# A change to a kernel

A Trainium2 kernel in raw Bass. Each change is traced through the code before it is run; then its result is given, and at the end why.

## The inputs

From the reference program:

~~~python
kernel_name = 'mk_vit_tower_cls_d1_tok_img768_r4_34872f'
~~~

The reference program's inputs, by name, type and shape:

~~~text
x: float32 [32, 3, 84, 84]
cls_tok: float32 [1, 1, 192]
L0_tok_conv_w: float32 [192, 3, 16, 16]
L0_tok_conv_b: float32 [192]
L0_tok_pos_table: float32 [1024, 192]
L0_attn_in_proj_w: float32 [16, 768, 192]
L0_attn_conv_w: float32 [16, 384, 1, 4]
L0_attn_conv_b: float32 [16, 384]
L0_attn_x_proj_w: float32 [16, 80, 384]
L0_attn_dt_proj_w: float32 [16, 384, 48]
L0_attn_dt_proj_b: float32 [16, 384]
L0_attn_A_log: float32 [16, 384, 16]
L0_attn_D: float32 [16, 384]
L0_attn_out_proj_w: float32 [16, 192, 384]
L0_attn_norm_w: float32 [16, 192]
L0_attn_final_norm_w: float32 [192]
L0_ffn_gate_w: float32 [8, 192]
L0_ffn_w13: float32 [8, 1024, 192]
L0_ffn_w2: float32 [8, 192, 512]
L0_ffn_norm_w: float32 [8, 192]
~~~

## The kernel

This version passes the check below. Parts that the changes do not touch are left out, as marked.

~~~python
import concourse.bass as bass
from concourse import mybir
from contextlib import ExitStack
NB, SEQ, D = 32, 26, 192
NTOK = NB * SEQ
TT = 104
NT = NTOK // TT
HB = NB // 2
HT = HB * SEQ
HNT = HT // TT
KP, KC = 128, 6
DC, DP = 2, 96
NL, I, NS, R, K = 16, 384, 16, 48, 4
IC = I // 128
XR = 96
BC0, NBC = 64, 2 * NS
UNITS = NS * IC
TPAD = K - 1 + SEQ
# ... lines 19 to 30 stand in the diff
ACT = mybir.ActivationFunctionType
AX = mybir.AxisListType
def embed_program(nc, a, h0, xres, eps5):
    with ExitStack() as ctx:
        def sb(name, shape, dt=fp32):
            return ctx.enter_context(nc.sbuf_tensor(name, shape, dt))
        def sem(name):
            return ctx.enter_context(nc.semaphore(name))
# ... lines 39 to 46 left out
        patch_in = [sem(f"patch_in{i}") for i in range(KC)]
        w_in, b_in = sem("w_in"), sem("b_in")
        eps_set = sem("eps_set")
        bias_ready, emb_ready, emb_taken = sem("bias_ready"), sem("emb_ready"), sem("emb_taken")
        stat_ready, mv_ready, ln_ready, rstd_ready, x_ready = (
            sem("stat_ready"), sem("mv_ready"), sem("ln_ready"), sem("rstd_ready"), sem("x_ready"))
        with nc.Block() as block:
            @block.sync
            def _(sp):
                sp.dma_start(wconv[:], a["wconv"]).then_inc(w_in, 16)
                for c in range(KC):
                    sp.dma_start(patches[:, c, :], a["patches"][:, c, :]).then_inc(patch_in[c], 16)
                sp.dma_start(posb[:], a["posb"]).then_inc(b_in, 16)
                sp.dma_start(cbias[:], a["cbias"]).then_inc(b_in, 16)
            @block.tensor
            def _(pe):
# ... lines 63 to 65 left out
                for j in range(NT):
                    if j >= 2:
                        pe.wait_ge(emb_taken, j - 1)
                    for c in range(KC):
                        mm = nc.tensor.matmul(ps[j % 2][:TT, :D], patches[:, c, j * TT:(j + 1) * TT],
# ... lines 71 to 73 left out
            def _(dve):
# ... lines 75 to 87 left out
                for j in range(NT):
                    nc.vector.tensor_scalar(xres[:, j, :], h0[:, j, :], mv[:, j, 0:1], rstd[:, j:j + 1],
                                            ALU.subtract, ALU.mult).then_inc(x_ready, 1)
            @block.scalar
            def _(act):
# ... lines 93 to 95 left out
                nc.scalar.activation(rstd[:], mv[:, :, 1], ACT.Ln, bias=eps5[:TT, 0:1]).then_inc(ln_ready, 1)
                act.wait_ge(ln_ready, 1)
                nc.scalar.activation(rstd[:], rstd[:], ACT.Exp, scale=-0.5).then_inc(rstd_ready, 1)
def mamba_program(nc, a, xres, eps5, ident):
    with ExitStack() as ctx:
        def sb(name, shape, dt=fp32):
            return ctx.enter_context(nc.sbuf_tensor(name, shape, dt))
        def sem(name):
            return ctx.enter_context(nc.semaphore(name))
        win = sb("win", [DP, DC, 2 * I])
        nw = sb("nw", [DP, DC])
        chan = sb("chan", [128, IC, K + 2])
        cdiag = sb("cdiag", [128, IC, K, 128])
        wxp = sb("wxp", [128, IC, XR])
        wdt = sb("wdt", [R, I])
        wout = sb("wout", [128, IC, D])
        dskip = sb("dskip", [128, IC])
# ... lines 113 to 119 stand in the diff
        rrms = sb("rrms", [TT, HNT])
        xn = sb("xn", [TT, HNT, D])
        hT = sb("hT", [DP, DC, HT])
        upad = sb("upad", [128, IC, HB, TPAD])
        uc = sb("uc", [128, IC, HT])
        zraw = sb("zraw", [128, IC, HT])
# ... lines 126 to 134 stand in the diff
        dt = [sb(f"dt{h}", [128, IC, HT]) for h in range(2)]
        dtu = [sb(f"dtu{h}", [128, IC, HT]) for h in range(2)]
        parts = [sb(f"parts{h}", [XR, HT], bf16) for h in range(2)]
# ... lines 138 to 156 stand in the diff
        sums_copied, y_ready = sem("sums_copied"), sem("y_ready")
# ... lines 158 to 172 stand in the diff
                def load_pre(l):
                    for dst, src in ((win, "win"), (nw, "nw"), (chan, "chan"), (wxp, "wxp"), (wdt, "wdt")):
                        s = a[src]
                        sp.dma_start(dst[:], s[bass.ds(l, 1)].rearrange(
                            "o p a b -> p (o a) b" if len(s.shape) == 4 else "o p a -> p (o a)")
                        ).then_inc(pre_in, 16)
                def load_post(l):
                    sp.dma_start(wout[:], a["wout"][bass.ds(l, 1)].rearrange("o p a b -> p (o a) b")
                                 ).then_inc(post_in, 16)
                    sp.dma_start(dskip[:], a["dskip"][bass.ds(l, 1)].rearrange("o p a -> p (o a)")
                                 ).then_inc(post_in, 16)
                def load_alog(l):
                    sp.dma_start(alog[:], a["alog"][bass.ds(l, 1)].rearrange("o p a -> p (o a)")
# ... lines 186 to 197 stand in the diff
                load_alog(0)
                load_post(0)
                layer(0, True, False)
                with sp.Fori(1, NL - 1) as l:
                    layer(l, False, False)
                layer(NL - 1, False, True)
# ... lines 204 to 240 stand in the diff
                for slot in range(UNITS):
                    pre(0, slot, 0)
                for h in range(2):
                    step(0, h, h == 0, False)
                with pool.Fori(1, NL - 1) as l:
                    for h in range(2):
                        step(l, h, False, False)
                for h in range(2):
# ... lines 249 to 262 stand in the diff
                            nc.scalar.activation(sq[:], xres[:, o * HNT + j, :], ACT.Square,
                                                 accum_out=ssq[:, j:j + 1]).then_inc(sq_done, 1)
                            act.wait_ge(sq_done, p * HNT + j + 1)
                        nc.scalar.activation(rrms[:], ssq[:], ACT.Ln, bias=eps5[:TT, 0:1], scale=1.0 / D
                                             ).then_inc(rms_ln, 1)
                        act.wait_ge(rms_ln, p + 1)
# ... lines 269 to 339 stand in the diff
                            act.wait_ge(exp_done, k * UNITS)
                        nc.scalar.activation(nega[:], alog[:], ACT.Exp).then_inc(nega_exp, 1)
                        act.wait_ge(nega_exp, l + 1)
                        nc.scalar.mul(nega[:], nega[:], -1.0).then_inc(nega_ready, 1)
# ... lines 344 to 365 stand in the diff
                    for h in range(2):
# ... lines 367 to 373 stand in the diff
                    if slot == 11:
                        dve.wait_ge(rms_ready, p + 1)
# ... lines 376 to 477 stand in the diff
                for h in range(2):
                    step(0, h, h == 0, False)
                with dve.Fori(1, NL - 1) as l:
                    for h in range(2):
                        step(l, h, False, False)
                for h in range(2):
                    step(NL - 1, h, False, h == 1)
                for i in range(IC):
                    finish_y(2 * NL, 1, i, NL * 32)
                for i in range(2):
# ... lines 488 to 593 stand in the diff
                for slot in range(UNITS):
                    pre(0, slot, 0, IC * K)
# ... lines 596 to 606 left out
def gating_program(nc, a, h0, xres, eps5, ident, xl, zT, cw, cws):
    with ExitStack() as ctx:
        def sb(name, shape, dt=fp32):
            return ctx.enter_context(nc.sbuf_tensor(name, shape, dt))
        def sem(name):
            return ctx.enter_context(nc.semaphore(name))
# ... lines 613 to 630 left out
        pb = [ctx.enter_context(nc.psum_tensor(f"pg{i}", [128, 512], fp32)) for i in range(6)]
# ... lines 632 to 642 left out
        with nc.Block() as block:
# ... lines 644 to 682 left out
            def _(pe):
                def transposes(src, ready, full, copied):
                    for b in range(2 * DC):
# ... lines 686 to 689 left out
                        for jj in range(HNT):
                            mm = nc.tensor.transpose(pb[b][:DP, jj * TT:(jj + 1) * TT],
# ... lines 692 to 767 left out
        def sb(name, shape, dt=fp32):
            return ctx.enter_context(nc.sbuf_tensor(name, shape, dt))
        def sem(name):
            return ctx.enter_context(nc.semaphore(name))
# ... lines 772 to 778 left out
        pb = [ctx.enter_context(nc.psum_tensor(f"px{i}", [128, 512], fp32)) for i in range(8)]
# ... lines 780 to 884 left out
def build(nc, a, out):
    with ExitStack() as ctx:
        def sb(name, shape):
            return ctx.enter_context(nc.sbuf_tensor(name, shape, fp32))
# ... lines 889 to 891 left out
        ident = sb("ident", [128, 128])
# ... lines 893 to 904 left out
def kernel(**inputs):
# ... lines 906 to 910 left out
    rows = lambda t, p: t.reshape(t.shape[0], t.shape[1] // p, p, *t.shape[2:]).swapaxes(1, 2)
# ... lines 912 to 924 left out
    wxp = np.zeros((NL, I, XR), np.float32)
    wxp[:, :, :R] = xp[:, :, :R]
    wxp[:, :, BC0:] = xp[:, :, R:]
    chan = np.concatenate([f("L0_attn_conv_w").reshape(NL, I, K), f("L0_attn_conv_b")[:, :, None],
                           f("L0_attn_dt_proj_b")[:, :, None]], 2)
    ident = np.eye(128, dtype=np.float32)
    arrays = {
# ... lines 932 to 934 left out
        "ident": ident, "id3": np.tile(np.eye(NBC, dtype=np.float32), (3, 1)),
# ... lines 936 to 948 left out
    maps, a = {}, {}
# ... lines 950 to 955 stand in the diff
    return r.results[0]["out_0"]
~~~

## The check

Each version is built for the chip and then run in the instruction-level simulator with its race detector on. The run must end, and the outputs must be finite and agree with the reference within bounds. A version can fail by a data race, a semaphore race, a deadlock, NaN or inf, wrong values, a read of memory that it has not written, or a refusal by the build. The simulator fills memory that was never written with NaN and refuses most reads of bytes that still belong to an earlier tile.

## Change 1, to the kernel above

~~~diff
--- before.py
+++ after.py
@@ -19,12 +19,12 @@
 E, FF, CAP = 8, 512, 260
 FC = FF // 128
 LN_SLACK = 1.3e-7
-R_DBU, R_H, R_HC, R_DA = 6, 3, 4, 2
-NPRE = 31
-NPOST = 2 + IC
+R_DBU, R_H, R_HC = 4, 2, 2
+R_DA = 2
+NQ, QS = 4, NS // 4
+J_TR, J_U, J_CONV, J_XP, J_DT, J_Z, NPRE = 0, 2, 5, 8, 9, 12, 15
+O_Y, O_OUT, NPOST = 0, 3, 5
 NSH = NPRE + NPOST
-O_Y, O_OUT = 0, IC
-J_TR, J_U, J_Z0, J_CONV, J_Z1, J_XP, J_DT, J_B = 0, 2, 5, 6, 9, 11, 12, 15
 fp32 = mybir.dt.float32
 bf16 = mybir.dt.bfloat16
 ALU = mybir.AluOpType
@@ -113,7 +113,7 @@
         alog = sb("alog", [128, IC * NS])
         nega = sb("nega", [128, IC * NS])
         id3 = sb("id3", [XR, NBC])
-        sel = sb("sel", [XR, NBC, 128], bf16)
+        sel = sb("sel", [XR, NS, 128], bf16)
         one, third = sb("one", [128, 1]), sb("third", [128, 1])
         sq = sb("sq", [TT, D])
         ssq = sb("ssq", [TT, HNT])
@@ -126,9 +126,9 @@
         gA = sb("gA", [128, IC, HT])
         gB = sb("gB", [128, IC, HT])
         gC = sb("gC", [128, IC, HT])
-        gD = sb("gD", [128, IC, HT])
         gZ = sb("gZ", [128, IC, HT])
         dtr = sb("dtr", [R, HT])
+        brow = sb("brow", [NS, HT])
         resid = sb("resid", [XR, HT])
         u = [sb(f"u{h}", [128, IC, HT]) for h in range(2)]
         zs = [sb(f"zs{h}", [128, IC, HT]) for h in range(2)]
@@ -138,19 +138,19 @@
         sums = sb("sums", [TT, IC, HNT * 128])
         y = sb("y", [128, IC, HT])
         ball = sb("ball", [128, NS, HT])
-        dbu = sb("dbu", [128, R_DBU, HT])
-        hst = sb("hst", [128, R_H, HT])
-        hc = sb("hc", [128, R_HC, HT])
+        dbu = sb("dbu", [128, R_DBU, IC, HT])
+        hst = sb("hst", [128, R_H, IC, HT])
+        hc = sb("hc", [128, R_HC, IC, HT])
         pb = [ctx.enter_context(nc.psum_tensor(f"pm{i}", [128, 512], fp32)) for i in range(8)]
         yacc = pb[0:3]
-        cbank = pb[3:5]
-        dab = pb[5:7]
-        shared = pb[7]
+        cbank = pb[3]
+        dab = pb[4:6]
+        shared = pb[6:8]
         zeroed = sem("zeroed")
         pre_in, post_in, alog_in, id3_in = sem("pre_in"), sem("post_in"), sem("alog_in"), sem("id3_in")
         sel_ready, nega_exp, nega_ready = sem("sel_ready"), sem("nega_exp"), sem("nega_ready")
         diag_ready = sem("diag_ready")
-        sh_full, sh_free = sem("sh_full"), sem("sh_free")
+        sh_full, sh_free = sem("sh_full"), [sem("sh_free0"), sem("sh_free1")]
         exp_done, m1_done, scan_done, c_ready, m2_done, reduce_done = (
             sem("exp_done"), sem("m1_done"), sem("scan_done"), sem("c_ready"), sem("m2_done"),
             sem("reduce_done"))
@@ -158,15 +158,26 @@
         sq_done, rms_ln, rms_ready, xn_ready = sem("sq_done"), sem("rms_ln"), sem("rms_ready"), sem("xn_ready")
         uclamp, uexp, uln, usig, u_ready = sem("uclamp"), sem("uexp"), sem("uln"), sem("usig"), sem("u_ready")
         zclamp, zexp, zln, zsig, z_ready = sem("zclamp"), sem("zexp"), sem("zln"), sem("zsig"), sem("z_ready")
-        bc_hi, bc_r1, bc_mid, parts_ready = sem("bc_hi"), sem("bc_r1"), sem("bc_mid"), sem("parts_ready")
+        bc_hi, bc_mid, parts_ready = sem("bc_hi"), sem("bc_mid"), sem("parts_ready")
+        b_saved = sem("b_saved")
+        b_in = [sem(f"b_in{q}") for q in range(NQ)]
         dclamp, dexp, dln, dpoly = sem("dclamp"), sem("dexp"), sem("dln"), sem("dpoly")
         dpoly4, dpoly3 = sem("dpoly4"), sem("dpoly3")
         dt_ready, dtu_ready = sem("dt_ready"), sem("dtu_ready")
-        CREDIT = 6
+        CREDIT = R_DBU * IC
+        def first_of(x):
+            return isinstance(x, int) and x == 0
         def pre_tile(p, j):
-            return j if isinstance(p, int) and p == 0 else p * NSH - NPOST + j
+            if first_of(p):
+                return j % 2, j // 2, j
+            return (j - NPOST) % 2, p * (NSH // 2) + (j - NPOST) // 2, p * NSH + (j - NPOST)
         def post_tile(k, i):
-            return k * NSH - NPOST + (0 if isinstance(k, int) and k == 2 * NL else NPRE) + i
+            i = i - NPOST + (0 if isinstance(k, int) and k == 2 * NL else NPRE)
+            return i % 2, k * (NSH // 2) + i // 2, k * NSH + i
+        def wait_full(engine, tile):
+            engine.wait_ge(sh_full, tile[2] + 1)
+        def wait_taken(engine, tile):
+            engine.wait_ge(sh_free[tile[0]], tile[1] + 1)
         with nc.Block() as block:
             @block.sync
             def _(sp):
@@ -186,12 +197,13 @@
                                  ).then_inc(alog_in, 16)
                 def layer(l, first, last):
                     if not first:
-                        sp.wait_ge(sh_full, post_tile(2 * l, O_OUT + 1) + 1)
+                        sp.wait_ge(sh_full, post_tile(2 * l, O_OUT + 1)[2] + 1)
                         load_post(l)
                     if not last:
                         sp.wait_ge(nega_ready, l + 1)
                         load_alog(l + 1)
-                        sp.wait_ge(sh_free, pre_tile(2 * l + 1, J_DT + IC - 1) + 1)
+                    if not last:
+                        wait_taken(sp, pre_tile(l * 2 + 1, J_Z + IC - 1))
                         load_pre(l + 1)
                 sp.dma_start(id3[:], a["id3"]).then_inc(id3_in, 16)
                 load_pre(0)
@@ -204,37 +216,42 @@
             @block.gpsimd
             def _(pool):
                 def pre(p, slot, o):
-                    if slot in (22, 23, 24):
-                        i = slot - 22
+                    if slot in (24, 26, 28):
+                        i = (slot - 24) // 2
                         pool.wait_ge(usig, p * IC + i + 1)
                         nc.gpsimd.tensor_tensor(u[o][:, i, :], uc[:, i, :], gA[:, i, :], ALU.mult
                                                 ).then_inc(u_ready, 1)
-                    if slot in (27, 28, 29):
-                        i = slot - 27
+                    if slot in (38, 39, 40):
+                        i = slot - 38
+                        pool.wait_ge(dpoly4, p * IC + i + 1)
+                        nc.gpsimd.tensor_tensor(gC[:, i, :], gC[:, i, :], gA[:, i, :], ALU.mult
+                                                ).then_inc(dpoly3, 1)
+                    if slot in (42, 43, 44):
+                        i = slot - 42
+                        pool.wait_ge(dt_ready, p * IC + i + 1)
+                        nc.gpsimd.tensor_tensor(dtu[o][:, i, :], dt[o][:, i, :], u[o][:, i, :], ALU.mult
+                                                ).then_inc(dtu_ready, 1)
+                    if slot in (45, 46, 47):
+                        i = slot - 45
                         pool.wait_ge(zsig, p * IC + i + 1)
                         nc.gpsimd.tensor_tensor(zs[o][:, i, :], zraw[:, i, :], gZ[:, i, :], ALU.mult
                                                 ).then_inc(z_ready, 1)
-                    if slot in (33, 34, 35):
-                        i = slot - 33
-                        pool.wait_ge(dpoly4, p * IC + i + 1)
-                        nc.gpsimd.tensor_tensor(gC[:, i, :], gC[:, i, :], gA[:, i, :], ALU.mult
-                                                ).then_inc(dpoly3, 1)
-                    if slot in (39, 40, 41):
-                        i = slot - 39
-                        pool.wait_ge(dt_ready, p * IC + i + 1)
-                        nc.gpsimd.tensor_tensor(dtu[o][:, i, :], dt[o][:, i, :], u[o][:, i, :], ALU.mult
-                                                ).then_inc(dtu_ready, 1)
+                def times_b(k, h, n):
+                    if n == 0:
+                        pool.wait_ge(dtu_ready, k * IC + IC)
+                    if n % QS == 0:
+                        pool.wait_ge(b_in[n // QS], k * 16 + 16)
+                    pool.wait_ge(scan_done, k * UNITS + (n + 1) * IC)
+                    nc.gpsimd.tensor_tensor(
+                        dbu[:, n % R_DBU, :, :], dtu[h][:],
+                        ball[:, n, :].rearrange("q (o t) -> q o t", o=1).to_broadcast([128, IC, HT]),
+                        ALU.mult).then_inc(m1_done, 1)
                 def step(l, h, first, last):
                     k = l * 2 + h
                     for v in range(UNITS):
                         n, i = divmod(v, IC)
-                        if v == 0:
-                            pool.wait_ge(dtu_ready, k * IC + IC)
                         if i == 0:
-                            pool.wait_ge(sh_free, pre_tile(k, J_B + n) + 1)
-                        pool.wait_ge(scan_done, k * UNITS + v - R_DBU + 1 + CREDIT)
-                        nc.gpsimd.tensor_tensor(dbu[:, v % R_DBU, :], dtu[h][:, i, :], ball[:, n, :],
-                                                ALU.mult).then_inc(m1_done, 1)
+                            times_b(k, h, n)
                         if not last:
                             pre(k + 1, v, 1 - h)
                 nc.gpsimd.memset(upad[:], 0.0).then_inc(zeroed, 1)
@@ -249,14 +266,35 @@
                     step(NL - 1, h, False, h == 1)
             @block.scalar
             def _(act):
-                def diagonals(l):
-                    for i in range(IC):
-                        for t in range(K):
-                            nc.scalar.activation(cdiag[:, i, t, :], ident[:], ACT.Copy,
-                                                 scale=chan[:, i, t:t + 1]).then_inc(diag_ready, 1)
-                def take(p, j, out, view, func=ACT.Identity, **kw):
-                    act.wait_ge(sh_full, pre_tile(p, j) + 1)
-                    return nc.scalar.activation(out, view, func, **kw)
+                def diagonal(i, t):
+                    nc.scalar.activation(cdiag[:, i, t, :], ident[:], ACT.Copy,
+                                         scale=chan[:, i, t:t + 1]).then_inc(diag_ready, 1)
+                def take(tile, out, rows, func=ACT.Identity, **kw):
+                    wait_full(act, tile)
+                    src = shared[tile[0]][rows, :HT]
+                    if len(out.shape) == 3:
+                        src = src.rearrange("q (b t) -> q b t", t=SEQ)
+                    return nc.scalar.activation(out, src, func, **kw)
+                def sigmoid(x, i, p, clamped, exps, lns, done):
+                    act.wait_ge(clamped, p * IC + i + 1)
+                    nc.scalar.activation(x[:, i, :], x[:, i, :], ACT.Exp, scale=-1.0).then_inc(exps, 1)
+                    act.wait_ge(exps, p * IC + i + 1)
+                    nc.scalar.activation(x[:, i, :], x[:, i, :], ACT.Ln, bias=one[:, 0:1]).then_inc(lns, 1)
+                    act.wait_ge(lns, p * IC + i + 1)
+                    nc.scalar.activation(x[:, i, :], x[:, i, :], ACT.Exp, scale=-1.0).then_inc(done, 1)
+                def save_b(p):
+                    if not first_of(p):
+                        for q in range(NQ):
+                            act.wait_ge(b_in[q], p * 16)
+                    act.wait_ge(bc_hi, p * 3 + 2)
+                    act.dma_start(a["brows"], brow[:]).then_inc(b_saved, 16)
+                def spread_b(p, q):
+                    if not first_of(p):
+                        act.wait_ge(m1_done, p * NS + ((q + 1) * QS - NS))
+                    act.wait_ge(b_saved, p * 16 + 16)
+                    act.dma_start(ball[:, q * QS:(q + 1) * QS, :],
+                                  a["brows"][q * QS:(q + 1) * QS, :].rearrange("(o n) t -> o n t", o=1)
+                                  .to_broadcast([128, QS, HT])).then_inc(b_in[q], 16)
                 def pre(p, slot, o):
                     if slot == 10:
                         for j in range(HNT):
@@ -269,71 +307,52 @@
                         nc.scalar.activation(rrms[:], rrms[:], ACT.Exp, scale=-0.5).then_inc(rms_ready, 1)
                     if slot in (13, 14):
                         c = slot - 13
-                        take(p, J_TR + c, hT[:, c, :], shared[:DP, :HT], scale=nw[:, c:c + 1]
-                             ).then_inc(sh_free, 1)
-                    if slot in (15, 16, 17):
-                        i = slot - 15
-                        take(p, J_U + i, upad[:, i, :, K - 1:],
-                             shared[:, :HT].rearrange("q (b t) -> q b t", t=SEQ)).then_inc(sh_free, 1)
-                    if slot in (18, 22, 23):
-                        i = (18, 22, 23).index(slot)
-                        take(p, J_Z0 if i == 0 else J_Z1 + i - 1, zraw[:, i, :], shared[:, :HT]
-                             ).then_inc(sh_free, 1)
-                    if slot in (19, 20, 21):
-                        i = slot - 19
-                        take(p, J_CONV + i, uc[:, i, :], shared[:, :HT], bias=chan[:, i, K:K + 1]
-                             ).then_inc(sh_free, 1)
-                    if slot in (22, 23, 24):
-                        i = slot - 22
-                        act.wait_ge(uclamp, p * IC + i + 1)
-                        nc.scalar.activation(gA[:, i, :], gA[:, i, :], ACT.Exp, scale=-1.0).then_inc(uexp, 1)
-                        act.wait_ge(uexp, p * IC + i + 1)
-                        nc.scalar.activation(gA[:, i, :], gA[:, i, :], ACT.Ln, bias=one[:, 0:1]).then_inc(uln, 1)
-                        act.wait_ge(uln, p * IC + i + 1)
-                        nc.scalar.activation(gA[:, i, :], gA[:, i, :], ACT.Exp, scale=-1.0).then_inc(usig, 1)
-                    if slot in (24, 25, 26):
-                        i = slot - 24
-                        act.wait_ge(zclamp, p * IC + i + 1)
-                        nc.scalar.activation(gZ[:, i, :], gZ[:, i, :], ACT.Exp, scale=-1.0).then_inc(zexp, 1)
-                        act.wait_ge(zexp, p * IC + i + 1)
-                        nc.scalar.activation(gZ[:, i, :], gZ[:, i, :], ACT.Ln, bias=one[:, 0:1]).then_inc(zln, 1)
-                        act.wait_ge(zln, p * IC + i + 1)
-                        nc.scalar.activation(gZ[:, i, :], gZ[:, i, :], ACT.Exp, scale=-1.0).then_inc(zsig, 1)
-                    if slot == 26:
-                        take(p, J_XP, dtr[:], shared[:R, :HT]).then_inc(bc_hi, 1)
-                        nc.scalar.activation(parts[o][0:NBC, :], shared[BC0:XR, :HT], ACT.Identity
-                                             ).then_inc(bc_hi, 1)
-                    if slot in (28, 29, 30):
-                        i = slot - 28
-                        take(p, J_DT + i, uc[:, i, :], shared[:, :HT], bias=chan[:, i, K + 1:K + 2]
-                             ).then_inc(sh_free, 1)
-                    if slot in (31, 32, 33):
-                        i = slot - 31
+                        t = pre_tile(p, J_TR + c)
+                        take(t, hT[:, c, :], slice(0, DP), scale=nw[:, c:c + 1]).then_inc(sh_free[t[0]], 1)
+                    if slot in (16, 17, 18):
+                        i = slot - 16
+                        t = pre_tile(p, J_U + i)
+                        take(t, upad[:, i, :, K - 1:], slice(0, 128)).then_inc(sh_free[t[0]], 1)
+                    if slot in (20, 22, 24):
+                        i = (slot - 20) // 2
+                        t = pre_tile(p, J_CONV + i)
+                        take(t, uc[:, i, :], slice(0, 128), bias=chan[:, i, K:K + 1]).then_inc(sh_free[t[0]], 1)
+                    if slot in (22, 24, 26):
+                        sigmoid(gA, (slot - 22) // 2, p, uclamp, uexp, uln, usig)
+                    if slot == 30:
+                        t = pre_tile(p, J_XP)
+                        take(t, dtr[:], slice(0, R)).then_inc(bc_hi, 1)
+                        if not first_of(p):
+                            act.wait_ge(b_saved, p * 16)
+                        take(t, brow[:], slice(BC0, BC0 + NS)).then_inc(bc_hi, 1)
+                        take(t, parts[o][0:NBC, :], slice(BC0, XR)).then_inc(bc_hi, 1)
+                        save_b(p)
+                    if slot in (36, 37, 38):
+                        spread_b(p, slot - 36)
+                    if slot in (33, 34, 35):
+                        i = slot - 33
+                        t = pre_tile(p, J_DT + i)
+                        take(t, uc[:, i, :], slice(0, 128), bias=chan[:, i, K + 1:K + 2]
+                             ).then_inc(sh_free[t[0]], 1)
+                    if slot in (36, 37, 38):
+                        i = slot - 36
                         act.wait_ge(dclamp, p * IC + i + 1)
                         nc.scalar.activation(gA[:, i, :], gA[:, i, :], ACT.Exp).then_inc(dexp, 1)
                         act.wait_ge(dexp, p * IC + i + 1)
                         nc.scalar.activation(gC[:, i, :], gA[:, i, :], ACT.Identity, bias=third[:, 0:1],
                                              scale=-0.25).then_inc(dpoly4, 1)
                         nc.scalar.activation(gB[:, i, :], gA[:, i, :], ACT.Ln, bias=one[:, 0:1]).then_inc(dln, 1)
-                    if 31 <= slot < 31 + NS:
-                        n = slot - 31
-                        if prev_units is not None:
-                            act.wait_ge(m1_done, prev_units + n * IC + IC)
-                        take(p, J_B + n, ball[:, n, :], shared[:, :HT]).then_inc(sh_free, 1)
-                prev_units = None
-                act.wait_ge(zeroed, 5)
-                act.wait_ge(pre_in, 80)
-                diagonals(0)
-                for slot in range(UNITS):
-                    pre(0, slot, 0)
-                def copy_sums(k):
-                    for i in range(IC):
-                        act.wait_ge(reduce_done, (k - 1) * UNITS + (UNITS - IC + 1) + i)
-                        nc.scalar.copy(sums[:, i, :], yacc[i][:TT, :]).then_inc(sums_copied, 1)
+                    if slot in (39, 40, 41):
+                        i = slot - 39
+                        t = pre_tile(p, J_Z + i)
+                        take(t, zraw[:, i, :], slice(0, 128)).then_inc(sh_free[t[0]], 1)
+                    if slot in (43, 44, 45):
+                        sigmoid(gZ, slot - 43, p, zclamp, zexp, zln, zsig)
+                def copy_sums(k, i):
+                    act.wait_ge(reduce_done, k * NS)
+                    nc.scalar.copy(sums[:, i, :], yacc[i][:TT, :]).then_inc(sums_copied, 1)
                 def step(l, h, first, last):
-                    nonlocal prev_units
                     k = l * 2 + h
-                    prev_units = k * UNITS
                     if h == 0:
                         act.wait_ge(alog_in, l * 16 + 16)
                         if not first:
@@ -344,22 +363,34 @@
                         act.wait_ge(nega_ready, l + 1)
                     for v in range(UNITS):
                         n, i = divmod(v, IC)
-                        if v == 0:
-                            act.wait_ge(dt_ready, k * IC + IC)
+                        if n == 0:
+                            act.wait_ge(dt_ready, k * IC + i + 1)
                         act.wait_ge(scan_done, k * UNITS + v - R_DA + 1 + CREDIT)
                         nc.scalar.activation(
                             dab[v % R_DA][:, :HT].rearrange("q (b t) -> q b t", t=SEQ)[:, :, 1:],
                             dt[h][:, i, :].rearrange("q (b t) -> q b t", t=SEQ)[:, :, 1:],
                             ACT.Exp, scale=nega[:, i * NS + n:i * NS + n + 1]).then_inc(exp_done, 1)
-                        if v == 1 and not first:
-                            copy_sums(k)
+                        if v in (1, 2, 3) and not first:
+                            copy_sums(k, v - 1)
+                        if v == 5:
+                            spread_b(k, NQ - 1)
                         if not last:
-                            if h == 1 and v == 0:
-                                act.wait_ge(pre_in, l * 80 + 160)
-                                diagonals(l + 1)
+                            if h == 1 and 4 <= v < 10:
+                                if v == 4:
+                                    act.wait_ge(pre_in, l * 80 + 160)
+                                for t in range(2):
+                                    diagonal((v - 4) // 2, (v % 2) * 2 + t)
                             if v == 10 and not first:
-                                act.wait_ge(sh_free, post_tile(k, O_OUT + 1) + 1)
+                                wait_taken(act, post_tile(k, O_OUT))
+                                wait_taken(act, post_tile(k, O_OUT + 1))
                             pre(k + 1, v, 1 - h)
+                act.wait_ge(zeroed, 5)
+                act.wait_ge(pre_in, 80)
+                for i in range(IC):
+                    for t in range(K):
+                        diagonal(i, t)
+                for slot in range(UNITS):
+                    pre(0, slot, 0)
                 for h in range(2):
                     step(0, h, h == 0, False)
                 with act.Fori(1, NL - 1) as l:
@@ -367,7 +398,8 @@
                         step(l, h, False, False)
                 for h in range(2):
                     step(NL - 1, h, False, h == 1)
-                copy_sums(2 * NL)
+                for i in range(IC):
+                    copy_sums(2 * NL, i)
             @block.vector
             def _(dve):
                 def pre(p, slot, o):
@@ -376,102 +408,106 @@
                         for j in range(HNT):
                             nc.vector.tensor_scalar(xn[:, j, :], xres[:, o * HNT + j, :], rrms[:, j:j + 1],
                                                     None, ALU.mult).then_inc(xn_ready, 1)
-                    if slot in (20, 21, 22):
-                        i = slot - 20
-                        dve.wait_ge(sh_free, pre_tile(p, J_CONV + i) + 1)
+                    if slot in (21, 23, 25):
+                        i = (slot - 21) // 2
+                        wait_taken(dve, pre_tile(p, J_CONV + i))
                         nc.vector.tensor_scalar(gA[:, i, :], uc[:, i, :], -40.0, None, ALU.max
                                                 ).then_inc(uclamp, 1)
-                    if slot in (23, 24, 25):
-                        i = slot - 23
-                        dve.wait_ge(sh_free, pre_tile(p, J_Z0 if i == 0 else J_Z1 + i - 1) + 1)
-                        nc.vector.tensor_scalar(gZ[:, i, :], zraw[:, i, :], -40.0, None, ALU.max
-                                                ).then_inc(zclamp, 1)
-                    if slot == 26:
-                        dve.wait_ge(bc_hi, p * 2 + 2)
-                        nc.vector.tensor_tensor(resid[NBC:2 * NBC, :], shared[BC0:XR, :HT], parts[o][0:NBC, :],
-                                                ALU.subtract).then_inc(sh_free, 1)
-                    if slot == 27:
-                        dve.wait_ge(sh_free, pre_tile(p, J_XP) + 1)
+                    if slot == 31:
+                        t = pre_tile(p, J_XP)
+                        dve.wait_ge(bc_hi, p * 3 + 3)
+                        nc.vector.tensor_tensor(resid[NBC:2 * NBC, :], shared[t[0]][BC0:XR, :HT],
+                                                parts[o][0:NBC, :], ALU.subtract).then_inc(sh_free[t[0]], 1)
+                    if slot == 32:
+                        wait_taken(dve, pre_tile(p, J_XP))
                         nc.vector.tensor_copy(parts[o][NBC:2 * NBC, :], resid[NBC:2 * NBC, :]).then_inc(bc_mid, 1)
                         dve.wait_ge(bc_mid, p + 1)
                         nc.vector.tensor_tensor(parts[o][2 * NBC:XR, :], resid[NBC:2 * NBC, :],
                                                 parts[o][NBC:2 * NBC, :], ALU.subtract).then_inc(parts_ready, 1)
-                    if slot in (29, 30, 31):
-                        i = slot - 29
-                        dve.wait_ge(sh_free, pre_tile(p, J_DT + i) + 1)
+                    if slot in (34, 35, 36):
+                        i = slot - 34
+                        wait_taken(dve, pre_tile(p, J_DT + i))
                         nc.vector.tensor_scalar(gA[:, i, :], uc[:, i, :], 17.0, None, ALU.min
                                                 ).then_inc(dclamp, 1)
-                    if slot in (35, 36, 37):
-                        i = slot - 35
+                    if slot in (40, 41, 42):
+                        i = slot - 40
                         dve.wait_ge(dpoly3, p * IC + i + 1)
-                        nc.vector.scalar_tensor_tensor(gD[:, i, :], gC[:, i, :], -0.5, gA[:, i, :],
+                        nc.vector.scalar_tensor_tensor(gC[:, i, :], gC[:, i, :], -0.5, gA[:, i, :],
                                                        ALU.add, ALU.mult).then_inc(dpoly, 1)
                         dve.wait_ge(dpoly, (p * IC + i) * 3 + 1)
-                        nc.vector.scalar_tensor_tensor(gD[:, i, :], gD[:, i, :], 1.0, gA[:, i, :],
+                        nc.vector.scalar_tensor_tensor(gC[:, i, :], gC[:, i, :], 1.0, gA[:, i, :],
                                                        ALU.add, ALU.mult).then_inc(dpoly, 1)
                         dve.wait_ge(dpoly, (p * IC + i) * 3 + 2)
                         dve.wait_ge(dln, p * IC + i + 1)
-                        nc.vector.scalar_tensor_tensor(gD[:, i, :], gB[:, i, :], -LN_SLACK, gD[:, i, :],
+                        nc.vector.scalar_tensor_tensor(gC[:, i, :], gB[:, i, :], -LN_SLACK, gC[:, i, :],
                                                        ALU.add, ALU.max).then_inc(dpoly, 1)
                         dve.wait_ge(dpoly, (p * IC + i) * 3 + 3)
-                        nc.vector.tensor_tensor(dt[o][:, i, :], gD[:, i, :], uc[:, i, :], ALU.max
+                        nc.vector.tensor_tensor(dt[o][:, i, :], gC[:, i, :], uc[:, i, :], ALU.max
                                                 ).then_inc(dt_ready, 1)
+                    if slot in (41, 42, 43):
+                        i = slot - 41
+                        wait_taken(dve, pre_tile(p, J_Z + i))
+                        nc.vector.tensor_scalar(gZ[:, i, :], zraw[:, i, :], -40.0, None, ALU.max
+                                                ).then_inc(zclamp, 1)
                 def finish_y(k, o, i, loads):
+                    t = post_tile(k, O_Y + i)
                     if i == 0:
                         dve.wait_ge(post_in, loads)
-                    dve.wait_ge(sh_full, post_tile(k, O_Y + i) + 1)
+                    wait_full(dve, t)
                     nc.vector.scalar_tensor_tensor(y[:, i, :], u[o][:, i, :], dskip[:, i:i + 1],
-                                                   shared[:, :HT], ALU.mult, ALU.add).then_inc(sh_free, 1)
-                    dve.wait_ge(sh_free, post_tile(k, O_Y + i) + 1)
+                                                   shared[t[0]][:, :HT], ALU.mult, ALU.add
+                                                   ).then_inc(sh_free[t[0]], 1)
+                    wait_taken(dve, t)
                     if i == 0:
                         dve.wait_ge(z_ready, k * IC)
                     nc.vector.tensor_tensor(y[:, i, :], y[:, i, :], zs[o][:, i, :], ALU.mult
                                             ).then_inc(y_ready, 1)
                 def add_residual(k, o, i):
-                    dve.wait_ge(sh_full, post_tile(k, O_OUT + i) + 1)
+                    t = post_tile(k, O_OUT + i)
+                    wait_full(dve, t)
                     j = o * HNT + 2 * i
                     nc.vector.tensor_tensor(xres[:, j:j + 2, :], xres[:, j:j + 2, :],
-                                            shared[:TT, :2 * D].rearrange("q (a d) -> q a d", a=2),
-                                            ALU.add).then_inc(sh_free, 1)
-                def times_c(k, h, v):
-                    n, i = divmod(v, IC)
-                    dve.wait_ge(scan_done, k * UNITS + v + 1 + CREDIT)
+                                            shared[t[0]][:TT, :2 * D].rearrange("q (a d) -> q a d", a=2),
+                                            ALU.add).then_inc(sh_free[t[0]], 1)
+                def times_c(k, n):
+                    dve.wait_ge(scan_done, k * UNITS + (n + 1) * IC + CREDIT)
                     dve.wait_ge(c_ready, k * NS + n + 1)
-                    if v >= R_HC or not (isinstance(k, int) and k == 0):
-                        dve.wait_ge(reduce_done, k * UNITS + v - R_HC + 1)
-                    nc.vector.tensor_tensor(hc[:, v % R_HC, :], hst[:, v % R_H, :], cbank[n % 2][:, :HT],
-                                            ALU.mult).then_inc(m2_done, 1)
+                    if n >= R_HC or not first_of(k):
+                        dve.wait_ge(reduce_done, k * NS + n - R_HC + 1)
+                    nc.vector.tensor_tensor(
+                        hc[:, n % R_HC, :, :], hst[:, n % R_H, :, :],
+                        cbank[:, :HT].rearrange("q (o t) -> q o t", o=1).to_broadcast([128, IC, HT]),
+                        ALU.mult).then_inc(m2_done, 1)
                 def step(l, h, first, last):
                     k = l * 2 + h
                     for v in range(UNITS):
                         n, i = divmod(v, IC)
+                        if i == 0:
+                            dve.wait_ge(m1_done, k * NS + n + 1)
+                            if n >= R_H or not first:
+                                dve.wait_ge(m2_done, k * NS + n - R_H + 1)
                         dve.wait_ge(exp_done, k * UNITS + v + 1)
-                        dve.wait_ge(m1_done, k * UNITS + v + 1)
-                        if v == 0 and not first:
-                            dve.wait_ge(m2_done, k * UNITS)
-                        if v >= R_H:
-                            dve.wait_ge(m2_done, k * UNITS + v - R_H + 1)
-                        nc.vector.tensor_tensor_scan(hst[:, v % R_H, :], dab[v % R_DA][:, :HT],
-                                                     dbu[:, v % R_DBU, :], 0.0, ALU.mult, ALU.add
+                        nc.vector.tensor_tensor_scan(hst[:, n % R_H, i, :], dab[v % R_DA][:, :HT],
+                                                     dbu[:, n % R_DBU, i, :], 0.0, ALU.mult, ALU.add
                                                      ).then_inc(scan_done, 1)
-                        if v >= 1:
-                            times_c(k, h, v - 1)
+                        if i == 1 and n >= 1:
+                            times_c(k, n - 1)
                         if v in (3, 4, 5) and not first:
                             finish_y(k, 1 - h, v - 3, l * 32 + 32 * h)
-                        if v in (7, 9) and not first:
-                            add_residual(k, 1 - h, (v - 7) // 2)
+                        if v in (8, 9) and not first:
+                            add_residual(k, 1 - h, v - 8)
                         if not last:
                             pre(k + 1, v, 1 - h)
-                    times_c(k, h, UNITS - 1)
+                    times_c(k, NS - 1)
                 nc.vector.memset(one[:], 1.0).then_inc(zeroed, 1)
                 nc.vector.memset(third[:], 1.0 / 3.0).then_inc(zeroed, 1)
                 for b in dab:
                     nc.vector.memset(b[:], 0.0).then_inc(zeroed, 1)
-                for r in range(R_DBU):
-                    nc.vector.memset(dbu[:, r, 0:1], 0.0).then_inc(scan_done, 1)
+                for r in range(CREDIT):
+                    nc.vector.memset(dbu[:, r // IC, r % IC, 0:1], 0.0).then_inc(scan_done, 1)
                 dve.wait_ge(id3_in, 16)
-                nc.vector.tensor_copy(sel[:], id3[:].rearrange("q (n o) -> q n o", o=1).to_broadcast([XR, NBC, 128])
-                                      ).then_inc(sel_ready, 1)
+                nc.vector.tensor_copy(sel[:], id3[:, NS:].rearrange("q (n o) -> q n o", o=1)
+                                      .to_broadcast([XR, NS, 128])).then_inc(sel_ready, 1)
                 dve.wait_ge(zeroed, 5)
                 for slot in range(UNITS):
                     pre(0, slot, 0)
@@ -488,106 +524,105 @@
                     add_residual(2 * NL, 1, i)
             @block.tensor
             def _(pe):
-                def open_shared(t):
-                    if not (isinstance(t, int) and t == 0):
-                        pe.wait_ge(sh_free, t)
+                def open_shared(tile):
+                    if not first_of(tile[1]):
+                        pe.wait_ge(sh_free[tile[0]], tile[1])
+                    return shared[tile[0]]
                 def pre(p, slot, o, diagonals):
                     if slot in (12, 13):
                         c = slot - 12
-                        open_shared(pre_tile(p, J_TR + c))
+                        bank = open_shared(pre_tile(p, J_TR + c))
                         pe.wait_ge(xn_ready, p * HNT + HNT)
                         for j in range(HNT):
-                            mm = nc.tensor.transpose(shared[:DP, j * TT:(j + 1) * TT],
+                            mm = nc.tensor.transpose(bank[:DP, j * TT:(j + 1) * TT],
                                                      xn[:, j, c * DP:(c + 1) * DP], ident[:TT, :TT])
                         mm.then_inc(sh_full, 1)
-                    if slot in (14, 15, 16, 17, 21, 22):
-                        q = (14, 15, 16, 17, 21, 22).index(slot)
-                        j = J_U + q if q < 4 else J_Z1 + q - 4
-                        open_shared(pre_tile(p, j))
+                    if slot in (14, 15, 16, 35, 36, 37):
+                        q = (14, 15, 16, 35, 36, 37).index(slot)
+                        bank = open_shared(pre_tile(p, J_U + q if q < IC else J_Z + q - IC))
+                        if q == 0:
+                            wait_taken(pe, pre_tile(p, J_TR))
+                            wait_taken(pe, pre_tile(p, J_TR + 1))
                         for c in range(DC):
-                            mm = nc.tensor.matmul(shared[:, :HT], win[:, c, q * 128:(q + 1) * 128], hT[:, c, :],
+                            mm = nc.tensor.matmul(bank[:, :HT], win[:, c, q * 128:(q + 1) * 128], hT[:, c, :],
                                                   start=(c == 0), stop=(c == DC - 1))
                         mm.then_inc(sh_full, 1)
-                    if slot in (18, 19, 20):
-                        i = slot - 18
-                        open_shared(pre_tile(p, J_CONV + i))
+                    if slot in (17, 19, 21):
+                        i = (slot - 17) // 2
+                        bank = open_shared(pre_tile(p, J_CONV + i))
+                        wait_taken(pe, pre_tile(p, J_U + i))
                         if i == 0:
                             pe.wait_ge(diag_ready, diagonals)
                         for t in range(K):
-                            mm = nc.tensor.matmul(shared[:, :HT], cdiag[:, i, t, :], upad[:, i, :, t:t + SEQ],
+                            mm = nc.tensor.matmul(bank[:, :HT], cdiag[:, i, t, :], upad[:, i, :, t:t + SEQ],
                                                   start=(t == 0), stop=(t == K - 1))
                         mm.then_inc(sh_full, 1)
-                    if slot == 25:
-                        open_shared(pre_tile(p, J_XP))
-                        pe.wait_ge(u_ready, p * IC + IC)
+                    if slot == 28:
+                        bank = open_shared(pre_tile(p, J_XP))
                         for i in range(IC):
-                            mm = nc.tensor.matmul(shared[:XR, :HT], wxp[:, i, :], u[o][:, i, :],
+                            pe.wait_ge(u_ready, p * IC + i + 1)
+                            mm = nc.tensor.matmul(bank[:XR, :HT], wxp[:, i, :], u[o][:, i, :],
                                                   start=(i == 0), stop=(i == IC - 1))
                         mm.then_inc(sh_full, 1)
-                    if slot in (27, 28, 29):
-                        i = slot - 27
-                        open_shared(pre_tile(p, J_DT + i))
-                        nc.tensor.matmul(shared[:, :HT], wdt[:, i * 128:(i + 1) * 128], dtr[:],
+                    if slot in (31, 32, 33):
+                        i = slot - 31
+                        bank = open_shared(pre_tile(p, J_DT + i))
+                        if i == 0:
+                            pe.wait_ge(bc_hi, p * 3 + 1)
+                        nc.tensor.matmul(bank[:, :HT], wdt[:, i * 128:(i + 1) * 128], dtr[:],
                                          start=True, stop=True).then_inc(sh_full, 1)
-                    if 30 <= slot < 30 + NS:
-                        n = slot - 30
-                        open_shared(pre_tile(p, J_B + n))
-                        if n == 0:
-                            pe.wait_ge(parts_ready, p + 1)
-                        nc.tensor.matmul(shared[:, :HT], sel[:, n, :], parts[o][:], start=True, stop=True
-                                         ).then_inc(sh_full, 1)
+                def broadcast_c(k, h, n):
+                    if n == 0:
+                        pe.wait_ge(parts_ready, k + 1)
+                    if n >= 1 or not first_of(k):
+                        pe.wait_ge(m2_done, k * NS + n)
+                    nc.tensor.matmul(cbank[:, :HT], sel[:, n, :], parts[h][:], start=True, stop=True
+                                     ).then_inc(c_ready, 1)
+                def reduce(k, n):
+                    pe.wait_ge(m2_done, k * NS + n + 1)
+                    for i in range(IC):
+                        if n == 0 and not first_of(k):
+                            pe.wait_ge(sums_copied, (k - 1) * IC + i + 1)
+                        for j in range(HNT):
+                            mm = nc.tensor.matmul(yacc[i][:TT, j * 128:(j + 1) * 128],
+                                                  hc[:, n % R_HC, i, j * TT:(j + 1) * TT], ident[:],
+                                                  is_transpose=True, start=(n == 0 and j == 0),
+                                                  stop=(n == NS - 1 and j == HNT - 1), skip_group_check=True)
+                    mm.then_inc(reduce_done, 1)
+                def sums_back(k, i):
+                    bank = open_shared(post_tile(k, O_Y + i))
+                    pe.wait_ge(sums_copied, (k - 1) * IC + i + 1)
+                    for j in range(HNT):
+                        mm = nc.tensor.transpose(bank[:, j * TT:(j + 1) * TT],
+                                                 sums[:, i, j * 128:(j + 1) * 128], ident[:TT, :TT])
+                    mm.then_inc(sh_full, 1)
                 def out_projection(k, i):
-                    open_shared(post_tile(k, O_OUT + i))
+                    bank = open_shared(post_tile(k, O_OUT + i))
                     if i == 0:
                         pe.wait_ge(y_ready, k * IC)
                     for jj in range(2):
                         j = 2 * i + jj
                         for c in range(IC):
-                            mm = nc.tensor.matmul(shared[:TT, jj * D:(jj + 1) * D], y[:, c, j * TT:(j + 1) * TT],
+                            mm = nc.tensor.matmul(bank[:TT, jj * D:(jj + 1) * D], y[:, c, j * TT:(j + 1) * TT],
                                                   wout[:, c, :], start=(c == 0), stop=(c == IC - 1))
-                    mm.then_inc(sh_full, 1)
-                def broadcast_c(k, h, n):
-                    if n >= 2:
-                        pe.wait_ge(m2_done, k * UNITS + (n - 1) * IC)
-                    nc.tensor.matmul(cbank[n % 2][:, :HT], sel[:, NS + n, :], parts[h][:], start=True, stop=True
-                                     ).then_inc(c_ready, 1)
-                def reduce(k, v):
-                    n, i = divmod(v, IC)
-                    pe.wait_ge(m2_done, k * UNITS + v + 1)
-                    if n == 0 and not (isinstance(k, int) and k == 0):
-                        pe.wait_ge(sums_copied, (k - 1) * IC + i + 1)
-                    for j in range(HNT):
-                        mm = nc.tensor.matmul(yacc[i][:TT, j * 128:(j + 1) * 128],
-                                              hc[:, v % R_HC, j * TT:(j + 1) * TT], ident[:],
-                                              is_transpose=True, start=(n == 0 and j == 0),
-                                              stop=(n == NS - 1 and j == HNT - 1), skip_group_check=True)
-                    mm.then_inc(reduce_done, 1)
-                def sums_back(k, i):
-                    open_shared(post_tile(k, O_Y + i))
-                    pe.wait_ge(sums_copied, (k - 1) * IC + i + 1)
-                    for j in range(HNT):
-                        mm = nc.tensor.transpose(shared[:, j * TT:(j + 1) * TT],
-                                                 sums[:, i, j * 128:(j + 1) * 128], ident[:TT, :TT])
                     mm.then_inc(sh_full, 1)
                 def step(l, h, first, last):
                     k = l * 2 + h
                     broadcast_c(k, h, 0)
                     for v in range(UNITS):
                         n, i = divmod(v, IC)
-                        if i == 0 and n + 1 < NS:
-                            broadcast_c(k, h, n + 1)
-                        if v in (1, 2, 3) and not first:
-                            sums_back(k, v - 1)
-                        if v in (5, 7) and not first:
-                            out_projection(k, (v - 5) // 2)
+                        if i == 2 and n >= 1:
+                            broadcast_c(k, h, n)
+                            reduce(k, n - 1)
+                        if v in (2, 3, 4) and not first:
+                            sums_back(k, v - 2)
+                        if v in (6, 7) and not first:
+                            out_projection(k, v - 6)
                         if not last:
                             if h == 1 and v == 14:
                                 pe.wait_ge(pre_in, l * 80 + 160)
                             pre(k + 1, v, 1 - h, (l + 1 + h) * IC * K)
-                        if v >= 2:
-                            reduce(k, v - 2)
-                    reduce(k, UNITS - 2)
-                    reduce(k, UNITS - 1)
+                    reduce(k, NS - 1)
                 pe.wait_ge(zeroed, 5)
                 pe.wait_ge(sel_ready, 1)
                 pe.wait_ge(pre_in, 80)
@@ -950,6 +985,7 @@
     for name, v in arrays.items():
         maps[f"in_{name}"] = np.ascontiguousarray(v)
         a[name] = nc.dram_tensor(f"in_{name}", v.shape, fp32, kind="ExternalInput").ap()
+    a["brows"] = nc.dram_tensor("brows", (NS, HT), fp32, kind="Internal").ap()
     out = nc.dram_tensor("out_0", (NB, SEQ, D), fp32, kind="ExternalOutput").ap()
     build(nc, a, out)
     r = run_bass_kernel_spmd(nc, [maps], core_ids=[0])
~~~

### Trace

1. The diff, in order.
   - Constants: rings R_DBU 4, R_H 2, R_HC 2, now counted in n; NPRE 15, NPOST 5, NSH 20; the J_ order puts Z last.
   - Buffers: `sel` is halved, `gD` goes, `brow` comes, and `dbu`, `hst`, `hc` gain an IC dimension. PSUM: `cbank` is one bank, `dab` is pb[4:6], `shared` is pb[6:8].
   - Semaphores: `sh_free` is split by bank; `b_saved` and four `b_in` are added; `bc_r1` goes.
   - Tile helpers return (bank, count in bank, global index).
   - sync: weight reload waits on J_Z. gpsimd: one product per n, other slots. scalar: B goes through DRAM `brows`, diagonals are spread out, copies of sums are split.
   - vector: `gC` in place, `times_c` per n. tensor: two shared banks, one `cbank`, B broadcasts removed. Host: the internal DRAM tensor.

2. Space. HT = 416, so a row is 1664 B. Growth: dbu +9984, hst +4992, hc +3328, brow +1664; sel −4096, gD −4992; net +10880. The mamba buffers:
   - win 6144, nw 8, chan 72, cdiag 6144, wxp 1152, wdt 1536, wout 2304, dskip 12, alog and nega 384, id3 128, sel 4096, one/third 8: 21988.
   - sq 768, ssq/rrms 32, xn 3072, hT 3328, upad 5568: 34756.
   - uc, zraw 9984, four g buffers 19968, dtr/brow/resid 4992: 69700.
   - u, zs, dt, dtu 39936, parts 1664, sums 6144, y 4992, ball 26624: 149060. dbu 19968, hst 9984, hc 9984: 188996.

   With h0, xres (6144 each), ident and eps5 the sum is about 201800 B. The Trainium skill (SBUF) gives about 208 KiB usable, 212992 B. Other live buffers in `build` are in omitted lines; the printed ones fit. PSUM is 3+1+2+2 = 8 banks.

3. Tile numbering. First pre: 0..14. Step k=0 does pre(1): 20+j−5 = 15..29. Step 1 does post(1): 20+i+10 = 30..34, then pre(2) = 35..49. Step 31: post 630..634; the tail post(32): 635..639. No gap. Tile 15: bank (−5)%2 = 1, count 10−3 = 7; odd tiles before it are 1..13, seven. Tile 30: bank 0, count 15, also right. PE issues TR 12,13; U 14-16; CONV 17,19,21; XP 28; DT 31-33; Z 35-37; post at v=2,3,4,6,7: the numeric order. `open_shared` holds a bank until its previous tile is released, so releases from ACT and DVE on one `sh_free` are serial.

4. Does a single `cbank` race? `broadcast_c(n)` waits `m2_done, k * NS + n`, so product n−1 has read it. For k=1, n=0 the value is 16, all of step 0. `times_c` waits `c_ready, k * NS + n + 1`. Closed.

5. Rings. Pool at n=4 waits scan_done 15 = 12 credits + scans 0..2, exactly slot 0's readers; at n=0 it waits 3, the three memsets of slot 0. DVE's scan at n=2 waits m2_done 1, the reader of `hst` slot 0. `times_c(2)` waits reduce_done 1. At k=1, n=0 the values are m2_done 15 and reduce_done 15: slot 0's user n=14 is done, and slot 1 is next guarded by 16. `dab`: v waits for v−1 scans plus credit, so the bank's reader v−2 is complete.

6. Who writes B rows, and is the DRAM round trip ordered? ACT writes `brow` after `b_saved, p * 16`. `save_b` waits `bc_hi, p * 3 + 2`, which covers dtr and brow, and all four `b_in` at p*16, so old reads of `brows` have finished. `spread_b` waits `b_saved, p * 16 + 16`. This matches the Trainium skill (DMA), which demands a completion wait before a DMA that reads what another wrote. The overwrite of `ball`: for p=k+1, q=2 the wait is m1_done ≥ 16k+12, so n ≤ 11 are consumed; q=3 is issued at v=5 of step k=p after m1_done ≥ 16k. Pool waits `b_in[n // QS], k * 16 + 16`. Each b_in has one DMA in flight. Closed.

7. `sel` takes `id3[:, NS:]`; column n is one at rows whose residue mod 32 is 16+n, which are the C rows of all three parts. `brow` takes BC0..BC0+16, the B rows, in fp32. The values agree with the old form.

8. Can the order of slots deadlock? Early step k=1: PE v=2 needs ACT v=1's copy, which needs reduce_done 16 from the end of step 0. DVE v=3 finishes y0, releasing the bank for PE v=4. DVE v=4 does times_c(0) (c_ready 17, issued at step start), needed by PE v=5. PE v=6 needs y from DVE v=5; DVE v=8,9 need PE v=6,7; ACT v=10 needs those after issuing exp 10, and DVE v=9 needs only exp 9. Closed.

9. Middle: PE slot 16 needs ACT slot 16's U0 take, which needs PE 14. PE 21 needs ACT 20. ACT 22 needs `uclamp` from DVE 21, which needs ACT 20. Pool 24/26/28 need ACT 22/24/26; PE 28 needs pool 28; ACT 30 needs PE 28; DVE 31 needs ACT 30; PE 32 needs DVE 31. DVE 31's times_c(9) needs PE 29. No cycle.

10. Late: PE 37 reuses the bank of Z0, taken by ACT only at slot 39. ACT's exp 39 needs scan 37, and DVE reaches it with PE work through 35 at most. times_c(12) at DVE 40 needs PE 38, after ACT 39; ACT 39 does not need DVE 40. Pool 38-40 need ACT 36-38, which need DVE 34-36. DVE 40-42 need pool 38-40; pool 42-44 need DVE 40-42, with `times_b` issued ahead in slot 42. Pool 45-47 need ACT 43-45, which need DVE 41-43. Last: times_c(15) needs broadcast_c(15) at PE v=47. No cycle.

11. Scratch lifetimes. `hT` now lives until Z at PE 37; ACT rewrites it only after taking Z2. `uc` is rewritten by DT after XP, which waited for every `u_ready`. `uc` for the next p follows ACT's `dt_ready` waits at n=0. `gC` in place has `dpoly` between each pair. `zraw` and `gZ` are reused after `z_ready` through finish_y. For p=1 that wait is absent: pool's prologue z products precede its `m1_done` products in a strict FIFO queue. The Trainium skill (GPSIMD) warns that cores may run ahead, but says completion takes all eight cores; each core does its shares in order, so m1_done from a later product covers the earlier one. Closed.

12. Weights. The reload waits for Z2 taken, after U, CONV, XP, DT and Z reads and ACT's bias reads. Diagonals at v=4..9 give (i,t) = (0,0..3),(1,0..3),(2,0..3), twelve increments; PE's `(l + 1 + h) * IC * K` matches. `post_in` counts are unchanged; `zeroed` still reaches 5 (upad, one, third, two dab).

13. Operands. Pool's product reads SBUF only, with a zero-step middle dimension; `times_c` has one PSUM input; DVE at slot 31 reads the XP bank after `bc_hi` 3p+3, so ACT is out of it. The take into `upad` is three-dimensional and gets the matching rearrange. The DMA to `ball` broadcasts on the source only, which the Trainium skill (DMA) allows.

14. Weighing. No fault was met. The riskiest new access is the `brows` round trip into `ball`, closed by `act.wait_ge(b_saved, p * 16 + 16)` and the m1_done wait in `spread_b`. The remaining doubts are the allocations in the omitted lines and the builder's handling of the new access patterns. The forecast is a pass.

Verdict before the run: it passes the check (chance of passing: 82 in 100).

### Result

The version passed the check.

## Why change 1 passed

A near version failed with a data race:

~~~text
RaceCondition: Single-core race (core 0)
WRITE(dbu) without proper synchronization with prior op READ(dbu) which is DVE instruction #164, but this WRITE is only synchronized with DVE instructions through #162.
Prior Instruction I-2836 : DVE TensorScalarPtr wait:S[exp_done]>=46 out=[dt.float32@hst_set+1248:[[2496, 128], [1, 416]]] in=[dt.float32@pm5_set:[[512, 128], [1, 416]], 0, dt.float32@dbu_set:[[3744, 128], [1, 416]]] op0=AluOpType.mult reverse0=False op1=AluOpType.add reverse1=False apply_transpose=False is_tensor_scalar_addr=False is_scalar_tensor_tensor=True is_tensor_tensor_scan=True negate_second_output=False  update:S[scan_done]++1
[cut]
~~~

From that version to this one:

~~~diff
--- before.py
+++ after.py
@@ -20,5 +20,5 @@
 FC = FF // 128
 LN_SLACK = 1.3e-7
-R_DBU, R_H, R_HC = 3, 2, 2
+R_DBU, R_H, R_HC = 4, 2, 2
 R_DA = 2
 NQ, QS = 4, NS // 4
~~~

The `dbu` ring is most exposed where one step ends and the next begins. The slot is `n % R_DBU`, and `n` restarts at 0 each step. The guard `pool.wait_ge(scan_done, k * UNITS + (n + 1) * IC)` counts straight on. The two agree across the boundary only if `R_DBU` divides NS = 16. This rule comes from the code.

With `R_DBU` 4, CREDIT is 12. At k=1, n=0 the wait is 51, so 39 scans are complete, through n=12. That is the last user of slot 0 in step 0. At n=1, 2 and 3 the wait likewise covers n=13, 14 and 15, the users of slots 1, 2 and 3.

With 3, CREDIT is 9. The same wait of 51 covers 42 scans, through n=13. But 15 % 3 = 0, so n=15 also reads slot 0, and the new product can overwrite it early.

The message fits. Its prior read waits `S[exp_done]>=46`, so v=45, n=15, i=0, and it reads `dbu` at offset 0 (slot 0) and writes `hst` at 1248 (slot 1). The message names the racing write only as `WRITE(dbu)`. It is likely the first gpsimd product of the second step. Only the constant differs between the two versions.

On a chip. No chip run of this version is shown, and a pass in the simulator leaves that open.

The trace in hindsight. The forecast was right, but the deciding case was not worked. Step 5 tests `dbu` only at n=4 and n=0 of the first step. It carries `hst` and `hc` over the boundary ("At k=1, n=0 the values are m2_done 15 and reduce_done 15") but not `dbu`, where wait 51 less 12 credits gives 39 scans, through n=12. The tests it made on `dbu` would also have passed a ring of 3. One sentence of step 11 is false: "`zraw` and `gZ` are reused after `z_ready` through finish_y." In step k, `finish_y` waits `z_ready, k * IC`, which covers the z products only through p=k-1, while the take for p=k+1 at ACT slot 39 overwrites the `zraw` that p=k's products read. What orders the reuse at every p is the argument the step gives for p=1 alone: gpsimd's z products for p=k precede its `m1_done` products of step k, which the scans wait for. The conclusion of step 11 stands. The result settles the doubts of step 14 for this build and simulator run: the allocations in omitted lines fit and the new access patterns were accepted. Steps 2 and 14 rested on those omitted lines.

To carry over. When a ring slot comes from an index that restarts each step while its guard counts continuously, check the first trips of the second step, and whether the ring size divides the trips per step.
